# A change to a kernel

A Trainium2 kernel in raw Bass. Each change is traced through the code before it is run; then its result is given, and at the end why.

## The inputs

From the reference program:

~~~python
kernel_name = 'mk_adj_preln_d1_adj_r2_326f29'
_drawn_inputs = setup_inputs
def setup_inputs(seed: int=0):
    np.random.seed(seed)
    _w = jnp.asarray
    def _rec_inputs():
        import jax
        import jax.numpy as jnp
        _gk = jax.random.key(seed)
        x = -0.0006058 + 1.001 * jax.random.normal(jax.random.fold_in(_gk, 1), (4096, 128), jnp.float32)
        _w = (1.0 + jnp.arange(4096, dtype=jnp.float32)) ** (-0.5)
        _w = _w / _w.mean()
        _pij = jnp.clip(0.00390625 * _w[:, None] * _w[None, :], 0.0, 1.0)
        _a = jax.random.uniform(jax.random.fold_in(_gk, 2), (4096, 4096)) < _pij
        adj = _a.astype(jnp.int32)
        return (x, adj)
    x, adj = _rec_inputs()
    def _L0_gnn_setup():
        import jax, jax.numpy as jnp
        import numpy as np
        N, F = (4000, 128)
        NEG_SLOPE = 0.2
        key = jax.random.key(seed)
        k1, k2, k3, k4, k5, k6, k7 = jax.random.split(key, 7)
        node_embeddings = jax.random.normal(k1, (N, F), dtype=jnp.float32)
        adj_matrix = jax.random.randint(k2, (N, N), 0, 2, dtype=jnp.int32)
        s = 1.0 / np.sqrt(F)
        W_w = jax.random.uniform(k3, (F, F), dtype=jnp.float32, minval=-s, maxval=s)
        W_b = jax.random.uniform(k4, (F,), dtype=jnp.float32, minval=-s, maxval=s)
        s2 = 1.0 / np.sqrt(2 * F)
        a_src = jax.random.uniform(k5, (F,), dtype=jnp.float32, minval=-s2, maxval=s2)
        a_dst = jax.random.uniform(k6, (F,), dtype=jnp.float32, minval=-s2, maxval=s2)
        a_b = jax.random.uniform(k7, (), dtype=jnp.float32, minval=-s2, maxval=s2)
        return {'node_embeddings': node_embeddings, 'adj_matrix': adj_matrix, 'W_w': W_w, 'W_b': W_b, 'a_src': a_src, 'a_dst': a_dst, 'a_b': a_b}
    _L0_gnn_all = _L0_gnn_setup()
    _L0_gnn_in = {k: v for k, v in _L0_gnn_all.items() if k in ('W_w', 'W_b', 'a_src', 'a_dst', 'a_b')}
    del _L0_gnn_all
    return {'x': x, 'adj': adj, 'L0_gnn_W_w': _L0_gnn_in['W_w'], 'L0_gnn_W_b': _L0_gnn_in['W_b'], 'L0_gnn_a_src': _L0_gnn_in['a_src'], 'L0_gnn_a_dst': _L0_gnn_in['a_dst'], 'L0_gnn_a_b': _L0_gnn_in['a_b']}
def setup_inputs(seed=0):
    import zlib
    import numpy as np
    out = dict(_drawn_inputs(seed))
    spreads = {}
    factors = {'L0_gnn_a_src': 8.0, 'L0_gnn_a_dst': 5.812}
    for name, (base, spread) in spreads.items():
        noise = np.random.default_rng([zlib.crc32(name.encode()), seed]).standard_normal(out[name].shape)
        drawn = base * np.exp(spread * noise) if base else spread * noise
        out[name] = jnp.asarray(drawn.astype(out[name].dtype))
    for name, factor in factors.items():
        out[name] = (out[name] * factor).astype(out[name].dtype)
    return out
~~~

## The kernel

This version passes the check below.

~~~python
from contextlib import ExitStack
import concourse.bass as bass
from concourse import mybir
def graph_attention_kernel(nc, x, adj, W_w, W_b, a_src, a_dst, a_b, ident_in, out):
    f32, f16, f8 = mybir.dt.float32, mybir.dt.float16, mybir.dt.float8e4
    i32, u32 = mybir.dt.int32, mybir.dt.uint32
    ALU = mybir.AluOpType
    ACT = mybir.ActivationFunctionType
    AX = mybir.AxisListType
    N, F = x.shape
    P = 128
    Q, C, B, K = 4, 8, 32, 4
    TILES = N // P
    EPS, SLOPE = 1e-5, 0.2
    ONE = 2.0 ** 14
    H_NORM = float(F) ** 0.5 * 1.001
    MASKED = -3e38
    RING = 4
    LEAD = RING - 1
    SPREAD = 10.0
    ACT_SIGNS = (1, 2)
    PAD = F + 1
    EDGE = 0x38383838
    x_v = x.rearrange("(q c b k) f -> q b c (k f)", q=Q, c=C, b=B, k=K)
    adj_q = adj.rearrange("(s c a k) (q j) -> c k s q a j", s=Q, c=C, a=B, k=K, q=Q)
    adj_rows = adj.rearrange("(q c b k) j -> c k q b j", q=Q, c=C, b=B, k=K)
    out_rows = out.rearrange("(q c b k) f -> c k q b f", q=Q, c=C, b=B, k=K)
    ctx = ExitStack()
    with ctx:
        def sb(name, shape, dt=f32):
            return ctx.enter_context(nc.sbuf_tensor(name, shape, dt))
        def sem(name):
            return ctx.enter_context(nc.semaphore(name))
        x_sb = sb("x_sb", [P, TILES, F])
        xn = sb("xn", [P, TILES, F])
        AT = sb("AT", [P, 2, C, 512], u32)
        hT = AT[:, 1].bitcast(f32).rearrange("p c i -> p (c i)")
        raw = sb("raw", [P, RING, 2, 1024], i32)
        adj8 = sb("adj8", [P, RING, 2048], f8)
        lo_mask = sb("lo_mask", [P, RING, 512], u32)
        hi_mask = sb("hi_mask", [P, RING, 512], u32)
        BD = sb("BD", [P, TILES, 2, 2, PAD], f16)
        nt_col = sb("nt_col", [P, TILES])
        B_col = sb("B_col", [P, TILES])
        D_col = sb("D_col", [P, TILES])
        A_col = sb("A_col", [P, TILES])
        C_col = sb("C_col", [P, TILES])
        red = sb("red", [P, 3])
        v3 = sb("v3", [3, 4])
        glob = sb("glob", [P, 4])
        ga = sb("ga", [P, 2, 2 * PAD])
        acc = sb("acc", [P, 2, 2 * PAD])
        tot = sb("tot", [P, 2, PAD + 1])
        attn = sb("attn", [P, 2, F])
        res = sb("res", [P, 2, F])
        H = sb("H", [P, TILES, F + 1])
        W_sb = sb("W_sb", [F, F])
        Ws = sb("Ws", [F, F])
        WsT = sb("WsT", [F, F])
        ident = sb("ident", [P, P])
        ones = sb("ones", [P, P])
        diag_b = sb("diag_b", [P, P])
        diag_e = sb("diag_e", [P, P])
        b_bc = sb("b_bc", [P, F])
        e_bc = sb("e_bc", [P, F])
        w_st = sb("w_st", [F, 2])
        w_src_bc = sb("w_src_bc", [F, P])
        w_dst_bc = sb("w_dst_bc", [F, P])
        bias_bc = sb("bias_bc", [F, P])
        junk = sb("junk", [F, F])
        b_col = sb("b_col", [F, 1])
        a_cols = sb("a_cols", [F, 2])
        ab_bc = sb("ab_bc", [P, 1])
        c_st = sb("c_st", [P, 2])
        vec = sb("vec", [P, 16])
        stats = sb("stats", [P, TILES, 6])
        mean = sb("mean", [P, TILES])
        var = sb("var", [P, TILES])
        rstd = sb("rstd", [P, TILES])
        tmp = sb("tmp", [P, TILES])
        s_col = sb("s_col", [P, TILES])
        t_col = sb("t_col", [P, TILES])
        s_bc = sb("s_bc", [P, N])
        flag = sb("flag", [P, 4], i32)
        t_bc = s_bc
        g_adj = raw[:, 0:2].rearrange("p r s j -> p (r s j)")
        g_pen = AT[:, 0].bitcast(f32).rearrange("p c i -> p (c i)")
        g_e = xn.rearrange("p t f -> p (t f)")
        g_pt = lo_mask[:, 0:2].bitcast(f32).rearrange("p r (k i) -> p r k i", k=K)
        g_max = sb("g_max", [P, 2])
        g_den = sb("g_den", [P, 1])
        g_out = sb("g_out", [P, F])
        ps = ctx.enter_context(nc.psum_tensor("ps", [P, 8, 512], f32))
        small_in = sem("small_in")
        x_in = [sem(f"x_in{i}") for i in range(4)]
        ssq_ready = sem("ssq_ready")
        scaled_ready = sem("scaled_ready")
        weights_in_psum = sem("weights_in_psum")
        weights_ready = sem("weights_ready")
        var_ready = sem("var_ready")
        std_ready = sem("std_ready")
        xn_ready = sem("xn_ready")
        xnT_in_psum = sem("xnT_in_psum")
        hT_ready = sem("hT_ready")
        H_in_psum = sem("H_in_psum")
        H_ready = sem("H_ready")
        st_ready = sem("st_ready")
        tbc_in_psum = sem("tbc_in_psum")
        tbc_ready = sem("tbc_ready")
        dve_order = sem("dve_order")
        act_gate = sem("act_gate")
        pe_gate = sem("pe_gate")
        sbc_in_psum = sem("sbc_in_psum")
        sbc_ready = sem("sbc_ready")
        red_ready = sem("red_ready")
        red_in_psum = sem("red_in_psum")
        v3_ready = sem("v3_ready")
        glob_in_psum = sem("glob_in_psum")
        glob_ready = sem("glob_ready")
        flag_ready = sem("flag_ready")
        factors_ready = sem("factors_ready")
        tables_hi_ready = sem("tables_hi_ready")
        raw_in = [sem(f"raw_in{i}") for i in range(RING)]
        raw_converted = sem("raw_converted")
        halves_turned = sem("halves_turned")
        act_signs = sem("act_signs")
        dve_signs = sem("dve_signs")
        lo_masks = sem("lo_masks")
        masks_ready = sem("masks_ready")
        steps_used = sem("steps_used")
        group_done = sem("group_done")
        ga_ready = sem("ga_ready")
        banks_free = sem("banks_free")
        evict_order = sem("evict_order")
        attn_ready = sem("attn_ready")
        res_ready = sem("res_ready")
        res_stored = [sem(f"res_stored{i}") for i in range(2)]
        g_adj_in = sem("g_adj_in")
        g_adj_free = sem("g_adj_free")
        g_e_ready = sem("g_e_ready")
        g_p_ready = sem("g_p_ready")
        g_pT_in_psum = sem("g_pT_in_psum")
        g_pT_ready = sem("g_pT_ready")
        g_pt_used = sem("g_pt_used")
        g_out_ready = sem("g_out_ready")
        g_out_stored = sem("g_out_stored")
        block = ctx.enter_context(nc.Block())
        @block.sync
        def _(sp):
            sp.dma_start(W_sb[:], W_w[:, :]).then_inc(small_in, 16)
            sp.dma_start(ident[:], ident_in[:, :]).then_inc(small_in, 16)
            sp.dma_start(b_col[:], W_b.rearrange("(f o) -> f o", o=1)).then_inc(small_in, 16)
            sp.dma_start(a_cols[:, 0:1], a_src.rearrange("(f o) -> f o", o=1)).then_inc(small_in, 16)
            sp.dma_start(a_cols[:, 1:2], a_dst.rearrange("(f o) -> f o", o=1)).then_inc(small_in, 16)
            sp.dma_start(ab_bc[:], a_b[0:1, 0:1].partition_broadcast(P)).then_inc(small_in, 16)
            for i in range(4):
                for c in (2 * i, 2 * i + 1):
                    sp.dma_start(x_sb[:, K * c:K * c + K, :].rearrange("p k f -> p (k f)"),
                                 x_v[:, :, c, :]).then_inc(x_in[i], 16)
            def load(h, c, k, pair):
                for i in range(2):
                    sp.dma_start(raw[:, h % RING, i, :], adj_q[c, k, 2 * pair + i]).then_inc(raw_in[h % RING], 16)
            for h in range(8 + RING):
                if h >= RING:
                    sp.wait_ge(raw_converted, h - RING + 1)
                load(h, h // 8, h % 8 // 2, h % 2)
            sp.wait_ge(flag_ready, 1)
            fast = sp.value_load(flag[0:1, 0:1], min_val=0, max_val=1)
            with sp.If(fast == 1):
                for i in range(2):
                    sp.sem_inc(res_stored[i], 16)
                def store(m):
                    for k in range(K):
                        sp.wait_ge(res_ready, 4 * m + (k + 3))
                        sp.dma_start(out_rows[m, k], res[:, k % 2, :]).then_inc(res_stored[k % 2], 16)
                def loads(m, r0, r1):
                    for r in range(r0, r1):
                        sp.wait_ge(raw_converted, 8 * m + (r - RING + 1))
                        load(r, m + r // 8, r % 8 // 2, r % 2)
                loads(0, 8 + RING, 19)
                with sp.Fori(0, C - 3) as m:
                    store(m)
                    loads(m, 19, 27)
                store(C - 3)
                loads(C - 3, 19, 24)
                store(C - 2)
                store(C - 1)
                for i in range(2):
                    sp.wait_ge(res_stored[i], 16 + 16 * TILES // 2)
            with sp.Else():
                for i in range(RING):
                    sp.wait_ge(raw_in[i], 32 * 3)
                sp.sem_inc(g_out_stored, 16)
                with sp.Fori(0, C) as c:
                    for k in range(K):
                        t = c * K + k
                        sp.wait_ge(g_adj_free, t + 1)
                        sp.dma_start(g_adj[:], adj_rows[c, k]).then_inc(g_adj_in, 16)
                        sp.wait_ge(g_out_ready, t + 2)
                        sp.dma_start(out_rows[c, k], g_out[:]).then_inc(g_out_stored, 16)
                sp.wait_ge(g_out_stored, 16 * TILES + 16)
        @block.scalar
        def _(act):
            act.wait_ge(small_in, 96)
            nc.scalar.activation(junk[:], W_sb[:], ACT.Square, accum_out=vec[:, 0:1]).then_inc(ssq_ready, 1)
            act.wait_ge(ssq_ready, 1)
            nc.scalar.activation(vec[:, 1:2], vec[:, 0:1], ACT.Sqrt).then_inc(ssq_ready, 1)
            def convert(h, at):
                act.wait_ge(raw_in[at % RING], (h // RING if isinstance(h, int) else h) * 32 + 32)
                if at >= RING:
                    act.wait_ge(halves_turned, at - RING + 1)
                nc.scalar.activation(adj8[:, at % RING, :], raw[:, at % RING].rearrange("p s j -> p (s j)"),
                                     ACT.Sign, saturate=False).then_inc(raw_converted, 1)
            for h in range(3):
                convert(h, h)
            act.wait_ge(var_ready, 1)
            nc.scalar.activation(rstd[:], var[:], ACT.Sqrt).then_inc(std_ready, 1)
            for g in range(8):
                act.wait_ge(xnT_in_psum, g + 1)
                nc.scalar.activation(hT[:, 512 * g:512 * g + 512], ps[:, g % 2, :], ACT.Relu).then_inc(hT_ready, 1)
                if g % 2:
                    convert(3 + g // 2, 3 + g // 2)
            convert(7, 7)
            act.wait_ge(flag_ready, 1)
            fast = act.value_load(flag[0:1, 0:1], min_val=0, max_val=1)
            with act.If(fast == 1):
                nc.scalar.activation(B_col[:], t_col[:], ACT.Exp, bias=glob[:, 0:1])
                nc.scalar.activation(D_col[:], t_col[:], ACT.Exp, bias=glob[:, 1:2], scale=SLOPE)
                nc.scalar.activation(A_col[:], A_col[:], ACT.Exp)
                nc.scalar.activation(C_col[:], C_col[:], ACT.Exp).then_inc(factors_ready, 1)
                act.wait_ge(weights_ready, 2)
                def sbc(g):
                    act.wait_ge(sbc_in_psum, g + 1)
                    nc.scalar.activation(s_bc[:, 512 * g:512 * g + 512], ps[:, 4 + g % 2, :], ACT.Identity,
                                         bias=c_st[:, 0:1]).then_inc(sbc_ready, 1)
                for g in range(8):
                    sbc(g)
                def tables_hi(c):
                    for t in range(K * c, K * c + K):
                        nc.scalar.activation(BD[:, t, 0, 0, :], H[:, t, :], ACT.Copy, scale=B_col[:, t:t + 1])
                        last = nc.scalar.activation(BD[:, t, 1, 0, :], H[:, t, :], ACT.Copy,
                                                    scale=D_col[:, t:t + 1])
                    last.then_inc(tables_hi_ready, 1)
                def step(m, r, build=False, turn=True):
                    c, ss = r % 8, m + r // 8
                    if build:
                        tables_hi(c)
                    if turn:
                        act.wait_ge(raw_in[r % RING], m * 64 + (32 * (r // RING) + 96))
                        act.wait_ge(halves_turned, 8 * m + (r + 5))
                        act.sem_inc(act_gate, 1)
                        nc.scalar.activation(adj8[:, r % RING, :], raw[:, r % RING].rearrange("p s j -> p (s j)"),
                                             ACT.Sign, saturate=False).then_inc(raw_converted, 1)
                    act.wait_ge(steps_used, 8 * m + (r + 1))
                    act.sem_inc(act_gate, 1)
                    signs = lo_mask[:, r % RING].bitcast(mybir.dt.int8).rearrange("p (i k) -> p k i", k=K)
                    for k in range(ACT_SIGNS[c % 2]):
                        last = nc.scalar.activation(signs[:, k], s_bc[:, bass.ds(ss * 512, 512)], ACT.Sign,
                                                    bias=t_col[:, K * c + k:K * c + k + 1])
                    last.then_inc(act_signs, 1)
                def evict(m):
                    for k in range(K):
                        if k < K - 1:
                            act.wait_ge(group_done, 3 * m + (k + 1))
                        else:
                            act.wait_ge(steps_used, 8 * m + (8 + RING))
                        act.wait_ge(banks_free, 4 * m + (k + 3))
                        act.sem_inc(act_gate, 1)
                        nc.scalar.activation(ga[:, k % 2, :], ps[:, k, 0:2 * PAD], ACT.Copy,
                                             scale=A_col[:, bass.ds(4 * m + k, 1)]).then_inc(ga_ready, 1)
                act.wait_ge(factors_ready, 1)
                act.wait_ge(H_ready, 8)
                act.wait_ge(sbc_ready, 8)
                for r in range(LEAD):
                    step(0, r, build=True)
                for r in range(LEAD, LEAD + 8):
                    step(0, r, build=r < 8)
                evict(0)
                with act.Fori(1, C - 2) as m:
                    for r in range(LEAD, LEAD + 8):
                        step(m, r)
                    evict(m)
                for r in range(LEAD, LEAD + 8):
                    step(C - 2, r, turn=r < 8)
                evict(C - 2)
                for r in range(LEAD, 8):
                    step(C - 1, r, turn=False)
                evict(C - 1)
            with act.Else():
                act.wait_ge(weights_ready, 2)
                for g in range(8):
                    act.wait_ge(tbc_in_psum, g + 1)
                    nc.scalar.activation(t_bc[:, 512 * g:512 * g + 512], ps[:, 4 + g % 2, :], ACT.Identity,
                                         bias=c_st[:, 1:2]).then_inc(tbc_ready, 1)
                with act.Fori(0, TILES) as t:
                    act.wait_ge(g_e_ready, t + 1)
                    nc.scalar.activation(g_e[:, :], g_e[:, :], ACT.Exp, bias=g_max[:, 1:2]).then_inc(g_p_ready, 1)
                    for g in range(8):
                        act.wait_ge(g_pT_in_psum, t * 8 + g + 1)
                        if g >= 2:
                            act.wait_ge(g_pt_used, t * 8 + (g + 7))
                        nc.scalar.copy(g_pt[:, g % 2], ps[:, g % 2, :].rearrange("p (a b) -> p a b", a=4)
                                       ).then_inc(g_pT_ready, 1)
        @block.vector
        def _(dve):
            order = [0]
            def link(ins):
                order[0] += 1
                ins.then_inc(dve_order, 1)
                dve.wait_ge(dve_order, order[0])
            V = nc.vector
            at_v = AT[:].rearrange("p x c (k q a) -> p x k q c a", k=K, q=Q)
            def turn(parity, r):
                for i in range(2):
                    last = V.transpose(at_v[:, parity, r // 2, 2 * (r % 2) + i],
                                       adj8[:, r % RING, 1024 * i:1024 * i + 1024].bitcast(u32)
                                       .rearrange("p (c b) -> p c b", c=C))
                last.then_inc(halves_turned, 1)
            V.memset(ones[:], 1.0)
            V.memset(red[:], 0.0)
            link(V.memset(H[:, :, F:F + 1], ONE))
            dve.wait_ge(small_in, 96)
            link(V.scalar_tensor_tensor(out=vec[:, 2:3], in0=b_col[:], scalar=-1.0, in1=b_col[:],
                                        op0=ALU.mult, op1=ALU.max))
            dve.wait_ge(ssq_ready, 2)
            link(V.scalar_tensor_tensor(out=vec[:, 3:4], in0=vec[:, 1:2], scalar=H_NORM, in1=vec[:, 2:3],
                                        op0=ALU.mult, op1=ALU.add))
            link(V.tensor_scalar(vec[:, 3:4], vec[:, 3:4], 1e-15, 1e37, ALU.max, ALU.min))
            link(V.tensor_scalar(vec[:, 4:5].bitcast(i32), vec[:, 3:4].bitcast(i32), 0x7F800000, None,
                                 ALU.bitwise_and))
            link(V.reciprocal(vec[:, 5:6], vec[:, 4:5]))
            link(V.tensor_scalar(vec[:, 5:6], vec[:, 5:6], ONE, None, ALU.mult))
            link(V.tensor_scalar(vec[:, 6:7], b_col[:], vec[:, 5:6], None, ALU.mult))
            V.tensor_scalar(Ws[:], W_sb[:], vec[:, 5:6], None, ALU.mult)
            V.tensor_scalar(diag_b[:], ident[:], vec[:, 6:7], None, ALU.mult)
            V.tensor_scalar(diag_e[:], ident[:], vec[:, 4:5], None, ALU.mult)
            V.tensor_scalar(bias_bc[:], ones[:], b_col[:], None, ALU.mult).then_inc(scaled_ready, 1)
            dve.wait_ge(weights_in_psum, 1)
            V.tensor_copy(WsT[:], ps[:, 7, 0:128])
            V.tensor_copy(b_bc[:], ps[:, 7, 128:256])
            V.tensor_copy(e_bc[:], ps[:, 7, 256:384])
            V.tensor_scalar(c_st[:, 0:1], ps[:, 7, 386:387], ab_bc[:], None, ALU.add)
            V.tensor_copy(c_st[:, 1:2], ps[:, 7, 387:388])
            V.tensor_copy(w_st[:], ps[:, 7, 384:386]).then_inc(weights_ready, 1)
            dve.wait_ge(weights_ready, 1)
            V.tensor_scalar(w_src_bc[:], ones[:], w_st[:, 0:1], None, ALU.mult)
            V.tensor_scalar(w_dst_bc[:], ones[:], w_st[:, 1:2], None, ALU.mult).then_inc(weights_ready, 1)
            for i in range(4):
                dve.wait_ge(x_in[i], 32)
                for t in range(8 * i, 8 * i + 8):
                    last = V.bn_stats(stats[:, t, :], x_sb[:, t, :])
            link(last)
            link(V.tensor_tensor(mean[:], stats[:, :, 1], stats[:, :, 4], ALU.add))
            link(V.tensor_tensor(tmp[:], stats[:, :, 1], stats[:, :, 4], ALU.subtract))
            link(V.tensor_scalar(mean[:], mean[:], 0.5, None, ALU.mult))
            link(V.tensor_tensor(tmp[:], tmp[:], tmp[:], ALU.mult))
            link(V.tensor_tensor(var[:], stats[:, :, 2], stats[:, :, 5], ALU.add))
            link(V.tensor_scalar(var[:], var[:], 1.0 / F, EPS, ALU.mult, ALU.add))
            V.scalar_tensor_tensor(out=var[:], in0=tmp[:], scalar=0.25, in1=var[:],
                                   op0=ALU.mult, op1=ALU.add).then_inc(var_ready, 1)
            dve.wait_ge(std_ready, 1)
            link(V.reciprocal(rstd[:], rstd[:]))
            link(V.tensor_tensor(tmp[:], rstd[:], rstd[:], ALU.mult))
            link(V.tensor_tensor(tmp[:], tmp[:], var[:], ALU.mult))
            link(V.tensor_scalar(tmp[:], tmp[:], -0.5, 1.5, ALU.mult, ALU.add))
            link(V.tensor_tensor(rstd[:], rstd[:], tmp[:], ALU.mult))
            for g in range(8):
                for t in range(4 * g, 4 * g + 4):
                    last = V.tensor_scalar(xn[:, t, :], x_sb[:, t, :], mean[:, t:t + 1], rstd[:, t:t + 1],
                                           ALU.subtract, ALU.mult)
                last.then_inc(xn_ready, 1)
                if g < 3:
                    dve.wait_ge(raw_converted, g + 1)
                    turn(0, g)
            for g in range(8):
                dve.wait_ge(H_in_psum, g + 1)
                V.tensor_tensor(H[:, 4 * g:4 * g + 4, 0:F], ps[:, 2 + g % 2, :].rearrange("p (a f) -> p a f", a=4),
                                b_bc[:].unsqueeze(1).to_broadcast([P, 4, F]), ALU.add).then_inc(H_ready, 1)
                if g % 2:
                    dve.wait_ge(raw_converted, 4 + g // 2)
                    turn(0, 3 + g // 2)
            st = ps[:, 6, 0:2 * TILES].rearrange("p (t s) -> p t s", s=2)
            V.tensor_scalar(s_col[:], st[:, :, 0], c_st[:, 0:1], None, ALU.add)
            V.tensor_scalar(t_col[:], st[:, :, 1], c_st[:, 1:2], None, ALU.add).then_inc(st_ready, 1)
            dve.wait_ge(st_ready, 1)
            V.tensor_copy(red[:, 2:3], vec[:, 3:4])
            V.tensor_reduce(red[:, 0:1], t_col[:], AX.X, ALU.max)
            link(V.tensor_scalar(nt_col[:], t_col[:], -1.0, None, ALU.mult))
            V.tensor_reduce(red[:, 1:2], nt_col[:], AX.X, ALU.max).then_inc(red_ready, 1)
            dve.wait_ge(red_in_psum, 1)
            link(V.tensor_reduce(v3[:, 0:1], ps[0:3, 7, 0:128], AX.X, ALU.max))
            V.tensor_scalar(v3[:, 1:4], ident[0:3, 0:3], v3[:, 0:1], None, ALU.mult).then_inc(v3_ready, 1)
            dve.wait_ge(glob_in_psum, 1)
            link(V.tensor_copy(glob[:, 1:4], ps[:, 7, 0:3]))
            V.tensor_scalar(A_col[:], s_col[:], glob[:, 1:2], 0.8, ALU.add, ALU.mult)
            link(V.tensor_tensor(glob[:, 0:1], glob[:, 1:2], glob[:, 2:3], ALU.add))
            V.tensor_scalar(glob[:, 0:1], glob[:, 0:1], SPREAD, None, ALU.is_le)
            link(V.tensor_scalar(glob[:, 3:4], glob[:, 3:4], 1e15, None, ALU.is_le))
            V.tensor_tensor(flag[:, 0:1], glob[:, 0:1], glob[:, 3:4], ALU.mult)
            link(V.tensor_scalar(C_col[:], A_col[:], -1.0, 0.0, ALU.mult, ALU.min))
            V.tensor_scalar(A_col[:], A_col[:], 0.0, None, ALU.min)
            V.tensor_scalar(glob[:, 0:1], glob[:, 1:2], -1.0, None, ALU.mult)
            link(V.tensor_scalar(glob[:, 1:2], glob[:, 1:2], -SLOPE, None, ALU.mult))
            dve.wait_ge(raw_converted, 8)
            turn(0, 7)
            dve.sem_inc(flag_ready, 1)
            fast = dve.value_load(flag[0:1, 0:1], min_val=0, max_val=1)
            with dve.If(fast == 1):
                dve.sem_inc(banks_free, 4)
                def tables_lo(c):
                    dve.wait_ge(tables_hi_ready, c + 1)
                    for t in range(K * c, K * c + K):
                        for part, col in ((0, B_col), (1, D_col)):
                            V.scalar_tensor_tensor(out=BD[:, t, part, 1, :], in0=H[:, t, :], scalar=col[:, t:t + 1],
                                                   in1=BD[:, t, part, 0, :], op0=ALU.mult, op1=ALU.subtract)
                def step(m, parity, r, build=False, turned=True):
                    c, ss = r % 8, m + r // 8
                    dve.wait_ge(steps_used, 8 * m + (r + 1))
                    signs = lo_mask[:, r % RING].bitcast(mybir.dt.uint8).rearrange("p (i k) -> p k i", k=K)
                    for k in range(ACT_SIGNS[c % 2], K):
                        last = V.tensor_scalar(signs[:, k], s_bc[:, bass.ds(ss * 512, 512)],
                                               nt_col[:, K * c + k:K * c + k + 1], float(EDGE & 255), ALU.is_lt, ALU.mult)
                    last.then_inc(dve_signs, 1)
                    if turned:
                        if r == 8:
                            dve.wait_ge(masks_ready, 8 * m + 8)
                        dve.wait_ge(raw_converted, 8 * m + (r + 9))
                        turn((parity + r // 8 + 1) % 2, r % 8)
                    if build:
                        tables_lo(c)
                    dve.wait_ge(dve_signs, 8 * m + (r + 1))
                    dve.wait_ge(act_signs, 8 * m + (r + 1))
                    if c == 0:
                        dve.wait_ge(halves_turned, 8 * ss + 8)
                    adjT = AT[:, (parity + r // 8) % 2, c, :]
                    V.scalar_tensor_tensor(out=lo_mask[:, r % RING], in0=adjT, scalar=EDGE, in1=lo_mask[:, r % RING],
                                           op0=ALU.bitwise_and, op1=ALU.bitwise_and).then_inc(lo_masks, 1)
                    dve.wait_ge(lo_masks, 8 * m + (r + 1))
                    V.scalar_tensor_tensor(out=hi_mask[:, r % RING], in0=adjT, scalar=EDGE, in1=lo_mask[:, r % RING],
                                           op0=ALU.bitwise_and, op1=ALU.bitwise_xor).then_inc(masks_ready, 1)
                def evict(m):
                    for k in range(K):
                        dve.wait_ge(ga_ready, 4 * m + (k + 1))
                        V.scalar_tensor_tensor(out=acc[:, k % 2, :], in0=ps[:, 4 + k, 0:2 * PAD],
                                               scalar=C_col[:, bass.ds(4 * m + k, 1)], in1=ga[:, k % 2, :],
                                               op0=ALU.mult, op1=ALU.add).then_inc(banks_free, 1)
                        dve.wait_ge(banks_free, 4 * m + (k + 5))
                        V.tensor_tensor(tot[:, k % 2, 0:PAD], acc[:, k % 2, 0:PAD], acc[:, k % 2, PAD:2 * PAD],
                                        ALU.add).then_inc(evict_order, 1)
                        dve.wait_ge(evict_order, 8 * m + (2 * k + 1))
                        V.reciprocal(tot[:, k % 2, PAD:PAD + 1], tot[:, k % 2, F:F + 1]).then_inc(evict_order, 1)
                        dve.wait_ge(evict_order, 8 * m + (2 * k + 2))
                        dve.wait_ge(res_ready, 4 * m + (k + 1))
                        V.scalar_tensor_tensor(out=attn[:, k % 2, :], in0=tot[:, k % 2, 0:F],
                                               scalar=tot[:, k % 2, PAD:PAD + 1], in1=e_bc[:],
                                               op0=ALU.mult, op1=ALU.mult).then_inc(attn_ready, 1)
                dve.wait_ge(sbc_ready, 8)
                dve.wait_ge(factors_ready, 1)
                for r in range(LEAD):
                    step(0, 0, r, build=True)
                for r in range(LEAD, LEAD + 8):
                    step(0, 0, r, build=r < 8)
                evict(0)
                with dve.Fori(0, (C - 4) // 2) as pair:
                    for odd in (1, 0):
                        m = 2 * pair + (2 - odd)
                        for r in range(LEAD, LEAD + 8):
                            step(m, odd, r)
                        evict(m)
                for m in (C - 3, C - 2):
                    for r in range(LEAD, LEAD + 8):
                        step(m, m % 2, r, turned=m < C - 2 or r < 8)
                    evict(m)
                for r in range(LEAD, 8):
                    step(C - 1, 1, r, turned=False)
                evict(C - 1)
            with dve.Else():
                dve.wait_ge(st_ready, 1)
                dve.wait_ge(tbc_ready, 8)
                pen_v = g_pen[:].rearrange("p (c k q b) -> p q c b k", c=C, k=K, q=Q)
                adj_v = g_adj[:].rearrange("p (q c b k) -> p q c b k", q=Q, c=C, b=B)
                base = order[0]
                LINKS = 6
                dve.sem_inc(g_adj_free, 1)
                dve.sem_inc(g_out_ready, 1)
                with dve.Fori(0, TILES) as t:
                    step = [0]
                    def glink(ins):
                        step[0] += 1
                        ins.then_inc(dve_order, 1)
                        dve.wait_ge(dve_order, t * LINKS + (base + step[0]))
                    dve.wait_ge(g_adj_in, t * 16 + 16)
                    for q in range(Q):
                        last = V.tensor_scalar(pen_v[:, q], adj_v[:, q], 0.0, MASKED, ALU.is_equal, ALU.mult)
                    last.then_inc(g_adj_free, 1)
                    dve.wait_ge(g_pt_used, t * 8 + 8)
                    glink(V.tensor_scalar(g_e[:, :], t_bc[:], s_col[:, bass.ds(t, 1)], None, ALU.add))
                    glink(V.scalar_tensor_tensor(out=g_e[:, :], in0=g_e[:, :], scalar=SLOPE, in1=g_e[:, :],
                                                 op0=ALU.mult, op1=ALU.max))
                    glink(V.tensor_tensor(g_e[:, :], g_e[:, :], g_pen[:], ALU.add))
                    glink(V.tensor_reduce(g_max[:, 0:1], g_e[:, :], AX.X, ALU.max))
                    V.tensor_scalar(g_max[:, 1:2], g_max[:, 0:1], -1e38, -1.0, ALU.max, ALU.mult).then_inc(g_e_ready, 1)
                    dve.wait_ge(g_pt_used, t * 8 + 16)
                    glink(V.reciprocal(g_den[:], ps[:, 2, F:F + 1]))
                    dve.wait_ge(g_out_stored, t * 16 + 16)
                    glink(V.scalar_tensor_tensor(out=g_out[:], in0=ps[:, 2, 0:F], scalar=g_den[:], in1=e_bc[:],
                                                 op0=ALU.mult, op1=ALU.mult))
                    V.tensor_tensor(g_out[:], g_out[:], x_sb[:, bass.ds(t, 1), :].rearrange("p o f -> p (o f)"),
                                    ALU.add).then_inc(g_out_ready, 1)
        @block.gpsimd
        def _(pool):
            pool.wait_ge(flag_ready, 1)
            fast = pool.value_load(flag[0:1, 0:1], min_val=0, max_val=1)
            with pool.If(fast == 1):
                pool.sem_inc(res_ready, 2)
                with pool.Fori(0, C) as m:
                    for k in range(K):
                        pool.wait_ge(attn_ready, 4 * m + (k + 1))
                        pool.wait_ge(res_stored[k % 2], m * 32 + (16 * (k // 2) + 16))
                        nc.gpsimd.tensor_tensor(res[:, k % 2, :], attn[:, k % 2, :],
                                                x_sb[:, bass.ds(4 * m + k, 1), :].rearrange("p o f -> p (o f)"),
                                                ALU.add).then_inc(res_ready, 1)
        @block.tensor
        def _(pe):
            T = nc.tensor
            pe.wait_ge(small_in, 96)
            pe.wait_ge(scaled_ready, 1)
            T.transpose(ps[:, 7, 0:128], Ws[:], ident[:])
            T.matmul(ps[:, 7, 128:256], ones[:], diag_b[:], start=True, stop=True)
            T.matmul(ps[:, 7, 256:384], ones[:], diag_e[:], start=True, stop=True)
            T.matmul(ps[:, 7, 384:386], W_sb[:], a_cols[:], start=True, stop=True)
            T.matmul(ps[:, 7, 386:388], bias_bc[:], a_cols[:], start=True, stop=True).then_inc(weights_in_psum, 1)
            def project(g):
                if g == 0:
                    pe.wait_ge(weights_ready, 2)
                pe.wait_ge(hT_ready, g + 1)
                if g >= 2:
                    pe.wait_ge(H_ready, g - 1)
                for t in range(4 * g, 4 * g + 4):
                    tile = hT[:, P * t:P * t + P]
                    T.matmul(ps[:, 6, 2 * t:2 * t + 2], tile, w_st[:], start=True, stop=True)
                    last = T.matmul(ps[:, 2 + g % 2, P * (t % 4):P * (t % 4) + P], tile, WsT[:],
                                    start=True, stop=True)
                last.then_inc(H_in_psum, 1)
                return last
            for g in range(8):
                pe.wait_ge(xn_ready, g + 1)
                if g >= 2:
                    pe.wait_ge(hT_ready, g - 1)
                for a in range(4):
                    last = T.transpose(ps[:, g % 2, P * a:P * a + P], xn[:, 4 * g + a, :], ident[:])
                last.then_inc(xnT_in_psum, 1)
                if g >= 1:
                    project(g - 1)
            project(7)
            pe.wait_ge(red_ready, 1)
            T.transpose(ps[0:3, 7, 0:128], red[:], ident[:]).then_inc(red_in_psum, 1)
            pe.wait_ge(v3_ready, 1)
            T.matmul(ps[:, 7, 0:3], ones[0:3, :], v3[:, 1:4], start=True, stop=True).then_inc(glob_in_psum, 1)
            pe.wait_ge(flag_ready, 1)
            fast = pe.value_load(flag[0:1, 0:1], min_val=0, max_val=1)
            with pe.If(fast == 1):
                for g in range(8):
                    if g >= 2:
                        pe.wait_ge(sbc_ready, g - 1)
                    T.matmul(ps[:, 4 + g % 2, :], w_src_bc[:], hT[:, 512 * g:512 * g + 512],
                             start=True, stop=True).then_inc(sbc_in_psum, 1)
                pe.wait_ge(sbc_ready, 8)
                pe.sem_inc(steps_used, RING)
                tables = BD[:].rearrange("p t x y f -> p t x (y f)")
                with pe.Fori(0, C) as ss:
                    for c in range(C):
                        pe.wait_ge(masks_ready, 8 * ss + (c + 1))
                        pe.sem_inc(pe_gate, 1)
                        los = lo_mask[:, c % RING].bitcast(f8).rearrange("p (i k) -> p k i", k=K)
                        his = hi_mask[:, c % RING].bitcast(f8).rearrange("p (i k) -> p k i", k=K)
                        for g in range(K):
                            if c == 0:
                                pe.wait_ge(banks_free, 4 * ss + (g + 1))
                                pe.sem_inc(pe_gate, 1)
                            for k in range(K):
                                first, final = c == 0 and k == 0, c == C - 1 and k == K - 1
                                T.matmul(ps[:, g, 0:2 * PAD], his[:, k, P * g:P * g + P], tables[:, K * c + k, 0],
                                         start=first, stop=final)
                                last = T.matmul(ps[:, 4 + g, 0:2 * PAD], los[:, k, P * g:P * g + P],
                                                tables[:, K * c + k, 1], start=first, stop=final)
                            if c == C - 1 and g < K - 1:
                                last.then_inc(group_done, 1)
                        last.then_inc(steps_used, 1)
            with pe.Else():
                for g in range(8):
                    if g >= 2:
                        pe.wait_ge(tbc_ready, g - 1)
                    T.matmul(ps[:, 4 + g % 2, :], w_dst_bc[:], hT[:, 512 * g:512 * g + 512],
                             start=True, stop=True).then_inc(tbc_in_psum, 1)
                pe.wait_ge(H_ready, 8)
                pe.sem_inc(g_pt_used, 8)
                with pe.Fori(0, TILES) as t:
                    pe.wait_ge(g_p_ready, t + 1)
                    for g in range(9):
                        if g < 8:
                            if g >= 2:
                                pe.wait_ge(g_pT_ready, t * 8 + g - 1)
                            for k in range(K):
                                last = T.transpose(ps[:, g % 2, P * k:P * k + P], g_e[:, P * (K * g + k):P * (K * g + k) + P], ident[:])
                            last.then_inc(g_pT_in_psum, 1)
                        if g >= 1:
                            pe.wait_ge(g_pT_ready, t * 8 + g)
                            if g == 1:
                                pe.wait_ge(g_out_ready, t + 1)
                            for k in range(K):
                                last = T.matmul(ps[:, 2, 0:F + 1], g_pt[:, (g - 1) % 2, k], H[:, 4 * (g - 1) + k, :],
                                                start=(g == 1 and k == 0), stop=(g == 8 and k == K - 1))
                            last.then_inc(g_pt_used, 1)
_INS = ['x', 'adj', 'L0_gnn_W_w', 'L0_gnn_W_b', 'L0_gnn_a_src', 'L0_gnn_a_dst', 'L0_gnn_a_b']
def kernel(**inputs):
    import numpy as _np
    import concourse.bacc as _bacc
    from concourse import mybir as _mybir
    from concourse.bass_utils import run_bass_kernel_spmd as _run
    nc = _bacc.Bacc("TRN2", target_bir_lowering=False, num_devices=1)
    arrays, args = {}, []
    for name in _INS + ['identity']:
        a = _np.eye(128, dtype=_np.float32) if name == 'identity' else _np.ascontiguousarray(inputs[name])
        if a.ndim == 0 or a.shape == (1,):
            a = a.reshape(1, 1)
        arrays[f"in_{name}"] = a
        args.append(nc.dram_tensor(f"in_{name}", a.shape, _mybir.dt.from_np(a.dtype), kind="ExternalInput").ap())
    shape = inputs['x'].shape
    args.append(nc.dram_tensor("out_0", shape, _mybir.dt.float32, kind="ExternalOutput").ap())
    graph_attention_kernel(nc, *args)
    r = _run(nc, [arrays], core_ids=[0])
    return r.results[0]["out_0"]
~~~

## The check

Each version is built for the chip and then run in the instruction-level simulator with its race detector on. The run must end, and the outputs must be finite and agree with the reference within bounds. A version can fail by a data race, a semaphore race, a deadlock, NaN or inf, wrong values, a read of memory that it has not written, or a refusal by the build. The simulator fills memory that was never written with NaN and refuses most reads of bytes that still belong to an earlier tile.

## Change 1, to the kernel above

~~~diff
--- before.py
+++ after.py
@@ -17,7 +17,7 @@
     MASKED = -3e38
     RING = 4
     LEAD = RING - 1
-    SPREAD = 10.0
+    SPREAD = 1.0
     ACT_SIGNS = (1, 2)
     PAD = F + 1
     EDGE = 0x38383838
@@ -475,6 +475,7 @@
                     step(C - 1, 1, r, turned=False)
                 evict(C - 1)
             with dve.Else():
+                dve.wait_ge(halves_turned, 8)
                 dve.wait_ge(st_ready, 1)
                 dve.wait_ge(tbc_ready, 8)
                 pen_v = g_pen[:].rearrange("p (c k q b) -> p q c b k", c=C, k=K, q=Q)
~~~

### Trace

1. The diff has two hunks.
- Hunk 1: `SPREAD` goes from 10.0 to 1.0. It feeds the `is_le` on `glob[:, 0:1]`, so `flag` and the branch of all five engines.
- Hunk 2: `dve.wait_ge(halves_turned, 8)` opens the DVE `Else`. It touches `halves_turned` and `AT[:, 0]`, aliased as `g_pen`.

2. Which branch runs? `glob[:, 0:1]` holds max(t) + max(-t), the range of t. `a_dst` is uniform in ±1/16 × 5.812 = ±0.363, std 0.21. W has std 0.051, so each entry of `w_st[:, 1]` has std √128 × 0.051 × 0.21 ≈ 0.12. A relu of a unit normal has std 0.58, so t has std √128 × 0.58 × 0.12 ≈ 0.8 across nodes. Over 4096 nodes the range is about 7 × 0.8 ≈ 5.6. That is below 10 and above 1: `flag` becomes 0, and the `Else` path, not run before, now runs.

3. Can the new wait be met? Before the branch `turn` runs for g = 0, 1, 2, then 3 to 6, then `turn(0, 7)`: 8 increments. The wait is met, and it orders the transposes into `AT[:, 0]` before the `pen_v` writes.

4. Does the `g_adj` load overrun users of `raw[:, 0:2]`? SP waits `raw_in[i] >= 96`; 12 loads over 4 slots give 3 × 32 = 96 each. ACT converts 0 to 7 finish before `flag_ready`, because DVE waits `raw_converted >= 8` first. Later loads wait `g_adj_free >= t + 1`, raised by the last `pen_v` read of trip t-1 on top of the preset 1. Both sides are closed.

5. PSUM banks 4 and 5 for `t_bc`: PE waits `tbc_ready >= g - 1`, ACT waits `tbc_in_psum >= g + 1`. `hT` is `AT[:, 1]`, and only parity 0 was turned, so it is intact.

6. The `g_pt_used` counts start at 8 and rise 8 per trip. DVE waits 8t+8 before rewriting `g_e`: 8, 16, and 256 at t=31. That increment follows PE's transposes of trip t-1. The wait at 8t+16 (264 at t=31, the final total) covers all of bank 2's group. ACT's wait 8t+g+7 for g=2, t=0 is 9, meaning the matmuls on `g_pt[:, 0]` are done. For g = 0, 1 of trip t≥1, ACT passes `g_e_ready >= t+1`, which DVE raises after 8t+8, so the chain holds.

7. Banks 0 and 1: PE waits `g_pT_ready >= 8t+g-1` for g≥2. For g = 0, 1, the previous trip's final wait was 8(t-1)+8, all copies done. Bank 2 restarts after `g_out_ready >= t+1`, raised after both DVE reads of trip t-1. At t=0 the earlier bank 2 readers are covered by `H_ready >= 8`.

8. `LINKS = 6`: four `glink` calls before `g_e_ready` and two after make 6, which agrees. `g_max[:, 1:2]` is rewritten only after 8t+8, which lies behind ACT's Exp through `g_p_ready`.

9. `g_out`: DVE waits `g_out_stored >= 16t+16` (preset 16). SP waits `g_out_ready >= t+2`. One store is in flight at a time, and the final wait of 528 equals 16 + 32 × 16.

10. Do the layouts agree? `hT` column 128(4c+k) + 32q + b is node (q, c, b, k). `pen_v` is ordered (c k q b) and is written from `adj_v` (q c b k), which matches. Transposed block K·g+k pairs with `H[:, 4g+k]`. The scale of `Ws`, 2^14/e per output feature, cancels through `e_bc` and the `ONE` column.

11. Empty rows exist, since the mean degree is 16 and high-index rows have roughly half that. There `g_e` is about -3e38, the max is clamped to -1e38, and the bias is 1e38. Exp gives 0, `g_den` is 1/0 = inf, and 0 × inf is NaN. Is that common? For the last row, w = 4096^-0.5 / mean, with mean ≈ 2·64/4096 ≈ 0.031, so w ≈ 0.5 and the expected degree is 16 × 0.5 = 8. P(empty) is e^-8 ≈ 3e-4, and e^-11.3 at row 2048. Summed over rows the expectation is about 0.25 to 0.3. An empty row would also give `tot[F]` = 0 in the fast path, which passes, so this draw has none.

12. Is the `g_pen` read ordered? The DVE writes `pen_v` in four instructions, and the last increments `g_adj_free`, which only SP waits on. The read `tensor_tensor(g_e, g_e, g_pen[:], add)` comes after two `glink` waits on later DVE instructions. The Trainium skill, "PSUM — Partial Sum Buffer", gives the VectorE queue as strict FIFO, and "VectorE: DVE Perf Modes" says a semaphore or one intervening op removes the stale read. The glinks close it. The rewrite in trip t+1 follows the third glink.

13. `s_col` is read after `st_ready >= 1`, raised by the `t_col` write issued after it. `t_bc` is read after `tbc_ready >= 8`. ACT's first Exp on `xn` follows PE's prologue transposes through `tbc_ready`. GpSimd has no `Else` work.

14. No certain fault was found on the newly live path. The riskiest access is the `pen_v` write over the transposes' `AT[:, 0]`, closed by `dve.wait_ge(halves_turned, 8)`. Residual risk lies in a path not exercised before. The forecast is a pass.

Verdict before the run: it passes the check (chance of passing: 77 in 100).

### Result

The version passed the check.

## Why change 1 passed

A near version failed with a data race:

~~~text
RaceCondition: Single-core race (core 0)
WRITE(AT) without proper synchronization with prior op WRITE(AT) which is DVE instruction #139, but this WRITE is only synchronized with DVE instructions through #138.
Prior Instruction I-1188 : DVE StreamTranspose wait:S[raw_converted]>=8 out=[dt.uint32@AT_set+448:[[8192, 128], [512, 8], [1, 32]]] in=[dt.uint32@adj8_set+1536:[[2048, 128], [1, 256]]] 
[cut]
~~~

From that version to this one:

~~~diff
--- before.py
+++ after.py
@@ -476,4 +476,5 @@
                 evict(C - 1)
             with dve.Else():
+                dve.wait_ge(halves_turned, 8)
                 dve.wait_ge(st_ready, 1)
                 dve.wait_ge(tbc_ready, 8)
~~~

`SPREAD = 1.0` lies below the estimated range of t (about 5.6), so `flag` is 0 and the `Else` path runs. There `g_pen` aliases `AT[:, 0]`, which `turn(0, 7)` has just written.

The near version's message names I-1188, the first transpose of `turn(0, 7)`: it waits `raw_converted>=8`, and offset 448 is k=3, q=2 (3·128 + 2·32). The later write is likely the `pen_v[:, q]` `tensor_scalar` for q=2. It was synchronized only through #138, likely the last `link`.

The other waits carry no completion of the transposes. `st_ready` was met earlier. `tbc_ready` and `g_adj_in` descend from the standalone `dve.sem_inc(flag_ready, 1)`. The Trainium skill, "PSUM — Partial Sum Buffer", says an increment on a sequencer instruction can fire before earlier engine work completes.

`dve.wait_ge(halves_turned, 8)` closes the gap. The eighth increment (3 + 4 + 1) is attached to the last transpose of `turn(0, 7)`.

The deciding rule comes from the message: two VectorE instructions that write the same bytes need a wait or an explicit drain between them, even though they are on one engine. The skill calls the VectorE queue FIFO and warns of same-engine read-after-write, but does not say that write-after-write harms the chip (not run). With `SPREAD = 10.0` the `Else` lines were likely never reached.

The trace in hindsight. Step 3 decided it: eight increments, with the wait ordering the transposes before the `pen_v` writes. Step 14 named that access as the riskiest.

Step 11 is false in two places. "Empty rows exist" is contradicted by its own ending and by the finite output. "about 0.25 to 0.3" recounts to about 0.23.

Step 2 rested on an estimate of the range of t. The near version's race on `AT` likely confirms that `Else` runs on these inputs. The pass settles, in the simulator, step 14's doubt about the newly live path.

To carry over. When a changed threshold sends a raw Bass kernel into a branch that was not running, list that branch's aliased buffers and check that each first write comes after a wait on an increment attached to the last earlier writer and to the earlier readers (or, where such an access is an engine's compute, to a later compute instruction of that engine), on the same engine too, where an explicit drain of that engine serves as well for its own compute. A chain that starts from a standalone `sem_inc` does not carry that writer's completion unless the engine of the `sem_inc` had already waited for it or drained.
